# A change to a kernel

A Trainium2 kernel in raw Bass. Each change is traced through the code before it is run; then its result is given, and at the end why.

## The inputs

The reference program's inputs, by name, type and shape:

~~~text
L0_attn_x: float32 [4, 256, 256]
L0_attn_w_qkv: float32 [256, 768]
L0_attn_q_scale: float32 [16]
L0_attn_k_scale: float32 [16]
L0_attn_norm1_w: float32 [256]
L0_attn_norm2_w: float32 [256]
L0_attn_gg_w1: float32 [256, 64]
L0_attn_gg_w2: float32 [64, 1]
L0_attn_w_o: float32 [256, 256]
L0_attn_mem_w1: float32 [256, 1024]
L0_attn_mem_w2: float32 [1024, 256]
L0_attn_ffn_w1: float32 [256, 682]
L0_attn_ffn_w3: float32 [256, 682]
L0_attn_ffn_w2: float32 [682, 256]
L0_ffn_W_up: float32 [256, 256]
L0_ffn_W_down: float32 [256, 256]
L0_ffn_W_gate: float32 [8, 256]
L0_ffn_W_expert: float32 [256, 256]
L1_attn_W_DKV_w: float32 [64, 256]
L1_attn_W_DKV_b: float32 [64]
L1_attn_W_UK_w: float32 [2048, 64]
L1_attn_W_UK_b: float32 [2048]
L1_attn_W_UV_w: float32 [2048, 64]
L1_attn_W_UV_b: float32 [2048]
L1_attn_W_KR_w: float32 [64, 128]
L1_attn_W_KR_b: float32 [64]
L1_attn_W_DQ_w: float32 [192, 256]
L1_attn_W_DQ_b: float32 [192]
L1_attn_W_UQ_w: float32 [2048, 192]
L1_attn_W_UQ_b: float32 [2048]
L1_attn_W_QR_w: float32 [64, 128]
L1_attn_W_QR_b: float32 [64]
L1_attn_W_O_w: float32 [256, 2048]
L1_attn_W_O_b: float32 [256]
L1_ffn_gate_w: float32 [16, 256]
L1_ffn_w1: float32 [16, 352, 256]
L1_ffn_w2: float32 [16, 256, 176]
L1_ffn_shared_w1: float32 [704, 256]
L1_ffn_shared_w2: float32 [256, 352]
~~~

## The kernel

This version passes the check below. Parts that the changes do not touch are left out, as marked.

~~~python
from contextlib import ExitStack
import numpy as np
import concourse.bass as bass
from concourse import mybir
F32 = mybir.dt.float32
R32 = mybir.dt.float32r
BF16 = mybir.dt.bfloat16
I32 = mybir.dt.int32
ALU = mybir.AluOpType
ACT = mybir.ActivationFunctionType
AX_X = mybir.AxisListType.X
T = 1024
NT = T // 128
SLOT = 832
NRAW = 3
NPART = 4
NMORE = 3
LAG = 5
NEG = -1.0e30
SM_OFF = {}
_at = 0
for _name, _n in (("ident", 128), ("cos", 32), ("sin", 32), ("qs", 16), ("ks", 16), ("dk", 2), ("dq", 2),
# ... lines 23 to 25 left out
SM_N = _at
CHUNKS = [("qkv0", 832, True), ("qkv1", 832, True)]
# ... lines 28 to 35 left out
CH_OFF = {}
# ... lines 37 to 40 left out
W_N = _at
class Engine:
    def __init__(self, sem):
        self.sem, self.count, self.todo, self.seen = sem, 0, [], {}
    def wait(self, *tokens):
        for sem, value in tokens:
            if self.seen.get(id(sem), 0) < value:
                self.seen[id(sem)] = value
                self.todo.append(lambda e, s=sem, v=value: e.wait_ge(s, v))
    def op(self, f, *tokens, signal=True):
        self.wait(*tokens)
        if signal:
            self.count += 1
            self.todo.append(lambda e: f(e).then_inc(self.sem, 1))
            return (self.sem, self.count)
        self.todo.append(f)
        return None
    def dma(self, out, in_, sem, value, *tokens):
        self.wait(*tokens)
        self.todo.append(lambda e: e.dma_start(out, in_).then_inc(sem, 16))
        return (sem, value)
    def play(self, e):
        for f in self.todo:
            f(e)
class Slot:
    def __init__(self, *parts):
        self.parts, self.free = parts, ()
class Ring:
    def __init__(self, slots):
        self.slots, self.at = slots, 0
    def take(self):
        s = self.slots[self.at % len(self.slots)]
        self.at += 1
        assert s.free is not None
        free, s.free = s.free, None
        return s, free
def build(nc, x, w, sm, sel, out):
    outer = ExitStack()
    with outer:
        def sb(name, shape, dt=F32, ctx=outer):
            return ctx.enter_context(nc.sbuf_tensor(name, shape, dt))
        def semaphore(name):
            return outer.enter_context(nc.semaphore(name))
        banks = [outer.enter_context(nc.psum_tensor(f"ps{i}", [128, 512], F32)) for i in range(8)]
        bank_free = [()] * 8
        def bank_ring(ids):
            r = Ring([Slot(banks[i]) for i in ids])
            for s, i in zip(r.slots, ids):
                s.free = bank_free[i]
            return r
        def ring_done(r, ids):
            for s, i in zip(r.slots, ids):
                bank_free[i] = s.free
        pe = Engine(semaphore("s_pe"))
        dve = Engine(semaphore("s_dve"))
        act = Engine(semaphore("s_act"))
        pool = Engine(semaphore("s_pool"))
        sp = Engine(semaphore("s_sp"))
        XO = sb("XO", [128, NT, 256])
        X1 = sb("X1", [128, NT, 256])
        NB = sb("NB", [128, NT, 256])
        AO = sb("AO", [128, NT, 256])
        AT = (sb("ATh", [128, 2, T], R32), sb("ATl", [128, 2, T], R32))
        BT = (sb("BTh", [128, 2, T], R32), sb("BTl", [128, 2, T], R32))
        SM = sb("SM", [128, SM_OFF["mask0"][0]])
        sm_ = lambda n: SM[:, SM_OFF[n][0]:SM_OFF[n][1]]
        ident = sm_("ident")
        raws = [(sb(f"wr{i}", [128, SLOT]), semaphore(f"s_w{i}")) for i in range(NRAW)]
        parts = [(sb(f"wh{i}", [128, SLOT], R32), sb(f"wl{i}", [128, SLOT], R32)) for i in range(NPART)]
        NTW = (sb("NTh", [128, 8, 256], R32), sb("NTl", [128, 8, 256], R32))
        MTW = (sb("MTh", [128, 2, 1024], R32), sb("MTl", [128, 2, 1024], R32))
        RTW = (sb("RTh", [128, 2, 16], R32), sb("RTl", [128, 2, 16], R32))
# ... lines 113 to 122 left out
        s_in = semaphore("s_in")
        s_sm = semaphore("s_sm")
        s_out = semaphore("s_out")
        xv = x.rearrange("(t p) d -> p t d", p=128)
        s_x2 = semaphore("s_x2")
# ... lines 128 to 132 left out
        slots = [[b, (), len(CHUNKS)] for b in parts]
        def more_slots(bufs, last, token):
            slots.extend([b, token, index[last]] for b in bufs)
            pump()
# ... lines 137 to 168 left out
        def chunk(name):
            i = index[name]
            if CHUNKS[i][2]:
                hi, lo = slot_of[i][0]
                return hi, lo, split_done[i]
            return raws[i % NRAW][0], None, loaded[i]
        def chunk_done(name, token):
            i = index[name]
            if CHUNKS[i][2]:
                slot_of[i][1:] = [(token,), slot_of[i][2], i]
            else:
                raw_read[i] = token
            pump()
# ... lines 182 to 184 left out
        s_mk = semaphore("s_mk")
        masks = AO[:, :, :].rearrange("p t d -> p (t d)")[:, 0:896]
        t_mk = sp.dma(masks, sm[:, n_early:], s_mk, 16)
        def mm3(o, terms, *tokens, first=True, last=True, skip=False, signal=True):
            n = len(terms)
            pe.wait(*tokens)
            t = None
            for i, ((lh, ll), (rh, rl)) in enumerate(terms):
                for c, (a, b) in enumerate(((lh, rh), (lh, rl), (ll, rh))):
                    fin = i == n - 1 and c == 2
                    t = pe.op(lambda e, a=a, b=b, s=(first and i == 0 and c == 0), p=(last and fin):
                              e.matmul(o, a, b, start=s, stop=p, skip_group_check=skip), signal=fin and signal)
            return t
        def split_from(hi, lo, src, *tokens, scale=None):
            if scale is None:
                a = act.op(lambda e: e.copy(hi, src), *tokens)
                return dve.op(lambda e: e.tensor_tensor(lo, src, hi.bitcast(F32), ALU.subtract), a)
            a = act.op(lambda e: e.activation(hi, src, ACT.Copy, scale=scale), *tokens)
            return dve.op(lambda e: e.scalar_tensor_tensor(out=lo, in0=src, scalar=scale, in1=hi.bitcast(F32),
                                                           op0=ALU.mult, op1=ALU.subtract), a)
        def turn(src, dst, ring, half, ready, free=(), scale=None):
            done = []
            for k in range(2):
# ... lines 208 to 218 left out
            return done[-1]
        def tilemean(src, half, ready):
            for c in range(4):
                t = half * 4 + c
                a = dve.op(lambda e, t=t: e.bn_stats(st[:, t, :], src[:, t, :]), ready[c], signal=True)
                a = dve.op(lambda e, t=t: e.bn_aggr(mv[:, t, :], st[:, t, :]), a)
            return a
        def rsqrt_small(o, i, *tokens):
            n = i.shape[-1]
            return pool.op(lambda e: e.tensor_tensor(o, i, negh[:, 0:n], ALU.pow), t_negh, *tokens)
        def rsqrt_newton(y, v, hx, tmp, *tokens):
            dve.op(lambda e: e.tensor_scalar(hx, v, -0.5, None, ALU.mult), *tokens)
            d = dve.op(lambda e: e.tensor_scalar(y.bitcast(I32), v.bitcast(I32), -0.5, 1597463007.0, ALU.mult, ALU.add))
            for _ in range(3):
                d = dve.op(lambda e: e.tensor_tensor(tmp, y, y, ALU.mult), d)
                d = dve.op(lambda e: e.tensor_tensor(tmp, tmp, hx, ALU.mult), d)
                d = dve.op(lambda e: e.scalar_tensor_tensor(out=y, in0=tmp, scalar=1.5, in1=y, op0=ALU.add,
                                                            op1=ALU.mult), d)
            return d
        def layernorm(src, dst, half, ready, free=()):
            a = tilemean(src, half, ready)
            hs = slice(half * 4, half * 4 + 4)
            a = dve.op(lambda e: e.tensor_scalar(ve[:, hs], mv[:, hs, 1], 1e-5, None, ALU.add), a)
            p = rsqrt_small(rs[:, hs], ve[:, hs], a)
            out_ = []
            for c in range(4):
                t = half * 4 + c
                out_.append(dve.op(lambda e, t=t: e.tensor_scalar(dst[:, t, :], src[:, t, :], mv[:, t, 0:1],
                                   rs[:, t:t + 1], ALU.subtract, ALU.mult), p, *free))
            return out_
        l0 = ExitStack()
        VK = sb("VK", [128, NT, 16 * 33], ctx=l0)
        QKT = sb("QKT", [128, 4, T], ctx=l0)
        KB = [sb("KB0", [128, 8, 256], ctx=l0)]
# ... lines 253 to 266 left out
        CT = sb("CT", [128, 2, 2, 16], ctx=lq)
        ST = sb("ST", [128, 2, 2, 16], ctx=lq)
# ... lines 269 to 333 left out
        def first_norm(half):
            hs = slice(half * 4, half * 4 + 4)
            xn[half] = layernorm(XO, X1, half, [t_x[half]] * 4)
            a = dve.op(lambda e, hs=hs: e.tensor_tensor(v2[:, hs], rs[:, hs], rs[:, hs], ALU.mult))
            a = dve.op(lambda e, hs=hs: e.tensor_tensor(v2[:, hs], v2[:, hs], mv[:, hs, 1], ALU.mult), a)
            a = dve.op(lambda e, hs=hs: e.tensor_scalar(v2[:, hs], v2[:, hs], 1e-6, None, ALU.add), a)
            p = rsqrt_small(r2[:, hs], v2[:, hs], a)
            rd0[half] = [dve.op(lambda e, t=t: e.tensor_scalar(NB[:, t, :], X1[:, t, :], r2[:, t:t + 1], None, ALU.mult), p,
                                xn[half][t % 4]) for t in range(half * 4, half * 4 + 4)]
        def first_turn(half):
            t_h[half] = turn(NB, AT, ring4, half, rd0[half], scale=sm_("nw")[:, 0:2])
# ... lines 345 to 351 left out
        def project(t):
# ... lines 353 to 365 left out
            QK, QS = s1.parts[0], s2.parts[0]
# ... lines 367 to 381 left out
        def head_norms(b):
            cs = slice(b * 64, b * 64 + 64)
            d = dve.op(lambda e: e.tensor_scalar(sso[:, cs], sso[:, cs], 1.0 / 16, 1e-6, ALU.mult, ALU.add), t_sq[2 * b + 1])
            t_rope[2 * b] = t_rope[2 * b + 1] = rsqrt_newton(rq[:, cs], sso[:, cs], hx[:, :], ntmp[:, :], d)
            ag = act.op(lambda e: e.activation(gt[:, 2 * b:2 * b + 2], gz[:, 2 * b:2 * b + 2], ACT.Tanh, scale=0.5),
                        t_gz[2 * b + 1])
            held[("g", b)] = dve.op(lambda e: e.scalar_tensor_tensor(out=gq[:, 2 * b:2 * b + 2], in0=gt[:, 2 * b:2 * b + 2],
                                    scalar=1.0, in1=sm_("dk"), op0=ALU.add, op1=ALU.mult), ag)
        def rotate(t):
# ... lines 391 to 393 left out
            QK, QS, QR = s1.parts[0], s2.parts[0], s3.parts[0]
# ... lines 395 to 409 left out
        def rotated(t):
            tt = t % 2
            s1, s2, s3, dc, pq = held[t]
            QS, QR = s2.parts[0], s3.parts[0]
# ... lines 414 to 454 left out
        ring_done(ring4, (4, 5, 6, 7))
        lq_end = (last_of(pe), last_of(act), last_of(dve), last_of(pool))
        lq.close()
        KB.append(sb("KB1", [128, 8, 256], ctx=l0))
        P0 = [sb(f"P0{i}", [128, 4, 128], ctx=l0) for i in range(2)]
        P1 = [sb(f"P1{i}", [128, 2, 256], ctx=l0) for i in range(3)]
        SS = [sb(f"SS{i}", [128, 512], ctx=l0) for i in range(2)]
        PT = [sb(f"PT{i}", [128, 512], ctx=l0) for i in range(3)]
        t_cb = act.op(lambda e: e.copy(identb[:, :], ident), t_sm)
        t_cb = act.op(lambda e: e.copy(mb0[:, :], masks[:, 0:512]), t_mk)
        t_cb = act.op(lambda e: e.copy(mb1[:, :], masks[:, 512:896]))
        for b in P1:
            t_p1z = pool.op(lambda e, b=b: e.memset(b[:, :, 0:64], 0.0), *lq_end)
        rS, rT, rO, rM = bank_ring((0, 1, 2)), bank_ring((3, 4)), bank_ring((5, 6)), bank_ring((7,))
        pr0 = Ring([Slot(b) for b in P0])
        pr1 = Ring([Slot(b) for b in P1])
        ssr = Ring([Slot(b) for b in SS])
        ptr = Ring([Slot(b) for b in PT])
        for r in (pr0, pr1, ssr, ptr):
            for s in r.slots:
                s.free = lq_end
        mxr = Ring([Slot(mx[:, i, :]) for i in range(6)])
        rcr = Ring([Slot(rc[:, i, :], rg[:, i, :]) for i in range(4)])
        kbr = Ring([Slot(b) for b in KB])
        kbr.slots[1].free = lq_end
        units = []
        for b in range(4):
# ... lines 482 to 487 left out
        def make_kb(b, g):
            s, fr = kbr.take()
            for h in range(8):
                eng = dve if h % 2 else pool
                tk = eng.op(lambda e, h=h, s=s: e.tensor_scalar(
                    s.parts[0][:, h, :], QKT[:, 2 + g, b * 256:(b + 1) * 256], sm_("mh")[:, h:h + 1], 0.0,
                    ALU.mult, ALU.add), t_qkt[2 * b], t_qkt[2 * b + 1], *fr)
                if h == 6:
                    tp = tk
            kb_now[(b, g)] = (s, (tp, tk))
        def scores(u):
            b, g, qt, h0, nh = u
            kb, tk = kb_now[(b, g)]
            s, fr = rS.take()
            bk = s.parts[0]
            n = 512 if qt == 0 else 384
            cols = slice(0, 128) if qt == 0 else slice(64, 256)
            pe.op(lambda e: e.matmul(bk[:, 0:n], QKT[:, g, b * 256 + qt * 128:b * 256 + qt * 128 + 128],
                                     kb.parts[0][:, h0:h0 + nh, cols], start=True, stop=False), *tk, *fr, signal=False)
            p = pe.op(lambda e: e.matmul(bk[:, 0:n], identb[:, :], (mb0 if qt == 0 else mb1)[:, :], start=False,
                                         stop=True), t_cb)
            if h0 + nh == 8 and qt == 1:
                kb.free = (p,)
            sm1, fm = mxr.take()
            m = sm1.parts[0]
            v = bk[:, 0:n].rearrange("p (h k) -> p h k", h=nh)
            d1 = dve.op(lambda e: e.tensor_reduce(m[:, 0:nh], v, AX_X, ALU.max), p, *fm)
            s2, f2 = ssr.take()
            d2 = dve.op(lambda e: e.tensor_tensor(s2.parts[0][:, 0:n].rearrange("p (h k) -> p h k", h=nh), v,
                                                  m[:, 0:nh].unsqueeze(2).to_broadcast([128, nh, n // nh]),
                                                  ALU.subtract), d1, *f2)
            s.free = (d2,)
            sm1.free = (d2,)
            s3, f3 = (pr0 if qt == 0 else pr1).take()
            dst = s3.parts[0][:, :, :] if qt == 0 else s3.parts[0][:, :, 64:256]
            a = act.op(lambda e: e.activation(dst, s2.parts[0][:, 0:n].rearrange("p (h k) -> p h k", h=nh), ACT.Exp),
                       d2, *f3)
            s2.free = (a,)
            return s3, a
        def turns(u, s3, a):
            b, g, qt, h0, nh = u
            s, fr = rT.take()
            bk = s.parts[0]
            pf = s3.parts[0][:, :, :].rearrange("p h k -> p (h k)")
            for c in range(4):
                p = pe.op(lambda e, c=c: e.transpose(bk[:, c * 128:(c + 1) * 128], pf[:, c * 128:(c + 1) * 128], ident),
                          a, t_p1z, *fr, signal=c == 3)
            s3.free = (p,)
            s4, f4 = ptr.take()
            a = act.op(lambda e: e.copy(s4.parts[0][:, :], bk[:, :]), p, *f4)
            s.free = (a,)
            return s4, a
        obank = {}
        def weigh(u, s4, a):
            b, g, qt, h0, nh = u
            t = 2 * b + qt
            if h0 == 0:
                obank[(b, g, qt)] = rO.take()
            so, fo = obank[(b, g, qt)]
            bk = so.parts[0]
            for i in range(nh):
                h = h0 + i
                o = bk[:, h * 33:(h + 1) * 33]
                H = 8 * g + h
                if qt == 0:
                    p = pe.op(lambda e, o=o, i=i, H=H: e.matmul(o, s4.parts[0][:, i * 128:(i + 1) * 128], vk4[:, t, H, :],
                              start=True, stop=True), a, t_v[t], t_ones, t_vk[t], *fo, signal=i == nh - 1)
                else:
                    for k in range(2):
                        p = pe.op(lambda e, o=o, i=i, k=k, H=H: e.matmul(
                            o, s4.parts[0][:, (2 * i + k) * 128:(2 * i + k + 1) * 128], vk4[:, t - 1 + k, H, :],
                            start=k == 0, stop=k == 1), a, t_v[t], t_ones, t_vk[t], *fo,
                            signal=i == nh - 1 and k == 1)
            s4.free = (p,)
            if h0 + nh < 8:
                return
            o3 = bk[:, 0:264].rearrange("p (h e) -> p h e", h=8)
            sr, fr = rcr.take()
            c1, c2 = sr.parts
            d = dve.op(lambda e: e.reciprocal(c1, o3[:, :, 32]), p, *fr)
            d1 = dve.op(lambda e: e.tensor_scalar(c2, c1, sm_("dq")[:, qt:qt + 1], None, ALU.mult), d)
            hd = slice(g * 128, g * 128 + 128)
            d2 = dve.op(lambda e: e.tensor_tensor(AO[:, t, hd].rearrange("p (h d) -> p h d", d=16), o3[:, :, 0:16],
# ... lines 571 to 578 left out
        def o_project(t, ring):
            hi, lo, tw = chunk("wo")
            s, fr = ring.take()
            b = s.parts[0]
            ts_ = slice(t * 128, (t + 1) * 128)
            p = mm3(b[:, 0:256], [((BT[0][:, k, ts_], BT[1][:, k, ts_]), (hi[:, k * 256:k * 256 + 256], lo[:, k * 256:k * 256 + 256]))
                                  for k in range(2)], tw, t_at[t // 4], *fr)
            t_ow[t] = act.op(lambda e: e.copy(AO[:, t, :], b[:, 0:256]), p)
            s.free = (t_ow[t],)
            if t == NT - 1:
                chunk_done("wo", p)
        def turn_qm(half, ring):
            t_qm[half] = turn(NB, AT, ring, half, t_ao[half * 4:half * 4 + 4])
        def turn_at(half, ring):
            t_at[half] = turn(AO, BT, ring, half, t_ao[half * 4:half * 4 + 4])
        fill = {29: lambda: turn_qm(0, rM), 31: lambda: turn_at(0, rM)}
        for t in range(4):
            fill[33 + 2 * t] = lambda t=t: o_project(t, rM)
        make_kb(0, 0)
        s_out_, t_out_ = {}, {}
        n = len(units)
        for i in range(n + 3):
            if 0 <= i - 2 < n:
                t_out_[i - 2] = turns(units[i - 2], *s_out_[i - 2])
            if i < n:
                if i % 6 == 3 and i // 6 + 1 < 8:
                    j = i // 6 + 1
                    make_kb(j // 2, j % 2)
# ... lines 607 to 609 left out
            if i in fill:
                fill[i]()
        ring_done(rS, (0, 1, 2))
        ring_done(rT, (3, 4))
        ring_done(rO, (5, 6))
        ring_done(rM, (7,))
        l0_end = (last_of(pe), last_of(act), last_of(dve), last_of(pool))
        l0.close()
        mlp = ExitStack()
        T1 = [sb(f"T1{i}", [128, 512], ctx=mlp) for i in range(2)]
        T2 = [sb(f"T2{i}", [128, 512], ctx=mlp) for i in range(2)]
        HH = [(sb(f"HHh{i}", [128, 512], R32, ctx=mlp), sb(f"HHl{i}", [128, 512], R32, ctx=mlp)) for i in range(3)]
        t1r = Ring([Slot(b) for b in T1])
        t2r = Ring([Slot(b) for b in T2])
        hr = Ring([Slot(*b) for b in HH])
        for r in (t1r, t2r, hr):
            for s in r.slots:
                s.free = l0_end
        more_slots([(sb(f"xh{i}", [128, SLOT], R32, ctx=mlp), sb(f"xl{i}", [128, SLOT], R32, ctx=mlp)) for i in range(NMORE)],
                   "down", l0_end)
        def run_mlp(names, gated, ring, xin, ready, before=(), after=lambda half: (), combine=None, lag=LAG, wait_for=1, at={}):
            n = len(names)
            yfree = [bank_free[i] for i in range(4)]
            pend, pieces, tail = [], list(before), {}
            ytok = [None] * NT
            def down(j, half, hslot, th):
                hi, lo, _ = chunk(names[j])
                o = 512 if gated else 256
                for c in range(4):
                    t = half * 4 + c
                    tk = mm3(ybank(t), [((hslot.parts[0][:, c * 128:(c + 1) * 128], hslot.parts[1][:, c * 128:(c + 1) * 128]),
                                         (hi[:, o:o + 256], lo[:, o:o + 256]))], th, *(yfree[t // 2] if j == 0 else ()),
                             first=(j == 0 and t % 2 == 0), last=j == n - 1, skip=True, signal=c == 3 or j == n - 1)
                    ytok[t] = tk
                hslot.free = (tk,)
# ... lines 645 to 650 left out
            def step(j, half):
# ... lines 652 to 654 left out
                got = []
                cc = combine is not None and j >= 3
                if cc:
                    sc, fc = ring.take()
                    pc = combine(sc.parts[0], j - 3, sl, *fc)
                for part in range(2 if gated else 1):
                    sg, fg = ring.take()
                    o = part * 256
                    pg = mm3(sg.parts[0][:, :], [((hi[:, o + k * 128:o + k * 128 + 128], lo[:, o + k * 128:o + k * 128 + 128]),
                                                  xs[k]) for k in range(2)], tw, ready[half], *fg)
                    got.append((sg, pg))
                s1, f1 = t1r.take()
                s2, f2 = t2r.take()
                A, B = s1.parts[0], s2.parts[0]
# ... lines 669 to 672 left out
                if gated:
                    su, pu = got[1]
                    u = su.parts[0]
                    d = dve.op(lambda e: e.tensor_tensor(B[:, :], A[:, :], u[:, :], ALU.mult), a, pu, *f2)
                    su.free = (d,)
                    s1.free = (d,)
                    if cc:
                        d = dve.op(lambda e, c=sc.parts[0]: e.tensor_tensor(B[:, :], B[:, :], c[:, :], ALU.mult), d, pc)
                        sc.free = (d,)
                else:
                    d = dve.op(lambda e: e.scalar_tensor_tensor(out=B[:, :], in0=A[:, :], scalar=1.0, in1=A[:, :],
                                                                op0=ALU.add, op1=ALU.mult), a, *f2)
                    s1.free = (d,)
                s3, f3 = hr.take()
                th = split_from(s3.parts[0][:, :], s3.parts[1][:, :], B[:, :], d, *f3)
                s2.free = (th,)
                pend.append((j, half, s3, th))
# ... lines 690 to 711 left out
        def ybank(t):
            return banks[t // 2][:, (t % 2) * 256:(t % 2) * 256 + 256]
        ring4 = bank_ring((4, 5, 6, 7))
        turn_qm(1, ring4)
        def second_half():
            turn_at(1, ring4)
            for t in range(4, 8):
                o_project(t, ring4)
        t_x1, t_xo, t_x, t_x2 = [None] * NT, [None] * NT, [None] * NT, [None] * NT
        t_hf, t_hm = [None, None], [None, None]
        def after_mem(half, y):
            def one(t):
                s1, f1 = t1r.take()
                A = s1.parts[0]
                a = act.op(lambda e: e.activation(A[:, 0:256], ybank(t), ACT.Tanh, scale=0.5), y[t | 1], *f1)
                bank_free[t // 2] = (a,)
                d = dve.op(lambda e: e.scalar_tensor_tensor(out=A[:, 0:256], in0=A[:, 0:256], scalar=1.0,
                           in1=AO[:, t, :], op0=ALU.add, op1=ALU.mult), a, t_ow[t])
                d = dve.op(lambda e: e.scalar_tensor_tensor(out=X1[:, t, :], in0=A[:, 0:256], scalar=0.5,
                           in1=X1[:, t, :], op0=ALU.mult, op1=ALU.add), d)
                s1.free = (d,)
                t_x1[t] = d
            def pair(c):
                one(half * 4 + c)
                one(half * 4 + c + 1)
            def norm():
                hs = slice(half * 4, half * 4 + 4)
                a = tilemean(X1, half, t_x1[half * 4:half * 4 + 4])
                a = dve.op(lambda e: e.tensor_tensor(v2[:, hs], mv[:, hs, 0], mv[:, hs, 0], ALU.mult), a)
                a = dve.op(lambda e: e.scalar_tensor_tensor(out=v2[:, hs], in0=v2[:, hs], scalar=1e-6,
                           in1=mv[:, hs, 1], op0=ALU.add, op1=ALU.add), a)
                p = rsqrt_small(r2[:, hs], v2[:, hs], a)
                norm.rd = [dve.op(lambda e, t=t: e.tensor_scalar(NB[:, t, :], X1[:, t, :], r2[:, t:t + 1], None, ALU.mult),
                                  p, t_qm[1]) for t in range(half * 4, half * 4 + 4)]
            def turned():
                for t in range(half * 4, half * 4 + 4):
                    t_xo[t] = pool.op(lambda e, t=t: e.tensor_tensor(XO[:, t, :], XO[:, t, :], X1[:, t, :], ALU.add),
                                      t_x1[t])
                t_hf[half] = turn(NB, BT, ring4, half, norm.rd, scale=sm_("nw")[:, 2:4])
# ... lines 751 to 754 left out
        def after_ffn(half, y):
            def add():
                for t in range(half * 4, half * 4 + 4):
                    t_x[t] = dve.op(lambda e, t=t: e.tensor_tensor(XO[:, t, :], XO[:, t, :], ybank(t), ALU.add),
                                    y[t | 1], t_xo[t])
                    bank_free[t // 2] = (t_x[t],)
            def norm():
                norm.rd = layernorm(XO, NB, half, t_x[half * 4:half * 4 + 4], free=(t_hf[half],))
            def turned():
                t_hn[half] = turn(NB, AT, ring4, half, norm.rd)
            return [add, norm, turned] + ([lambda: up(0), lambda: expert(0), lambda: ffn_down(0)] if half == 0 else [])
        t_r = [None, None]
        lg = [None] * NT
        t_rw = [None, None]
        t_hl = [None, None]
        def up(half):
            hi, lo, tw = chunk("up")
            sl = slice(half * 512, half * 512 + 512)
            for m in range(2):
                s, fr = ring4.take()
                b = s.parts[0]
                p = mm3(b[:, :], [((hi[:, m * 256 + k * 128:m * 256 + k * 128 + 128], lo[:, m * 256 + k * 128:m * 256 + k * 128 + 128]),
                                   (AT[0][:, k, sl], AT[1][:, k, sl])) for k in range(2)], tw, t_hn[half], *fr)
                a = act.op(lambda e, b=b, m=m: e.activation(BT[0][:, m, sl], b[:, :], ACT.Relu), p)
                d = dve.op(lambda e, b=b, m=m: e.scalar_tensor_tensor(
                    out=BT[1][:, m, sl], in0=b[:, :], scalar=0.0, in1=BT[0][:, m, sl].bitcast(F32), op0=ALU.max,
                    op1=ALU.subtract), a)
                s.free = (d,)
            t_r[half] = d
            if half == 1:
                chunk_done("up", p)
        def expert(half):
            hi, lo, tw = chunk("exp")
            for t in range(half * 4, half * 4 + 4):
                s, fr = ring4.take()
                b = s.parts[0]
                ts_ = slice(t * 128, (t + 1) * 128)
                p = mm3(b[:, 0:264], [((AT[0][:, k, ts_], AT[1][:, k, ts_]), (hi[:, k * 264:k * 264 + 264], lo[:, k * 264:k * 264 + 264]))
                                      for k in range(2)], tw, t_hn[half], *fr)
                d = dve.op(lambda e, b=b, t=t: e.max(top[:, t, :], b[:, 256:264]), p)
                lg[t] = act.op(lambda e, b=b, t=t: e.copy(AO[:, t, :], b[:, 0:256]), d)
                s.free = (lg[t],)
            if half == 1:
                chunk_done("exp", p)
            h = slice(half * 4, half * 4 + 4)
            d = dve.op(lambda e: e.tensor_tensor(e2[:, 0, h], top[:, h, 1], top[:, h, 0], ALU.subtract), d)
            a = act.op(lambda e: e.activation(e2[:, 1, h], e2[:, 0, h], ACT.Exp), d)
            d = dve.op(lambda e: e.tensor_scalar(e2[:, 2, h], e2[:, 1, h], 1.0, None, ALU.add), a)
# ... lines 803 to 805 left out
        def ffn_down(half):
            hi, lo, tw = chunk("down")
            for t in range(half * 4, half * 4 + 4):
                s, fr = ring4.take()
                b = s.parts[0]
                ts_ = slice(t * 128, (t + 1) * 128)
                p = mm3(b[:, 0:256], [((BT[0][:, k, ts_], BT[1][:, k, ts_]), (hi[:, k * 256:k * 256 + 256], lo[:, k * 256:k * 256 + 256]))
                                      for k in range(2)], tw, t_r[half], *fr)
                d = dve.op(lambda e, t=t: e.scalar_tensor_tensor(out=XO[:, t, :], in0=AO[:, t, :], scalar=e2[:, 0, t:t + 1],
# ... lines 815 to 820 left out
        def next_norm(half):
            next_norm.rd = layernorm(XO, NB, half, t_x2[half * 4:half * 4 + 4], free=(t_hn[half],))
        rest = run_mlp([f"ffn{j}" for j in range(6)], True, ring4, BT, t_hf, before=rest, after=after_ffn)
        next_norm(0)
        rd_l = [next_norm.rd, None]
        rest[0]()
        rest[1]()
        t_hl[0] = turn(NB, AT, ring4, 0, rd_l[0])
        mlp_end = (last_of(pe), last_of(act), last_of(dve), last_of(pool))
        mlp.close()
        l1 = ExitStack()
        QH = [(sb(f"QHh{i}", [128, 8, 256], R32, ctx=l1), sb(f"QHl{i}", [128, 8, 256], R32, ctx=l1)) for i in range(2)]
        UT = (sb("UTh", [128, 8, 256], R32, ctx=l1), sb("UTl", [128, 8, 256], R32, ctx=l1))
        CD = (sb("CDh", [128, T], R32, ctx=l1), sb("CDl", [128, T], R32, ctx=l1))
        x1f = X1[:, :, :].rearrange("p t d -> p (t d)")
        aof = AO[:, :, :].rearrange("p t d -> p (t d)")
        CF = x1f[:, 0:1024]
        CN = x1f[:, 1024:1536].rearrange("p (t c) -> p t c", t=NT)
        rr = sb("rr", [128, NT, 16], ctx=l1)
        rrs = sb("rrs", [128, NT, 16], ctx=l1)
        PB = [sb(f"PB{i}", [128, 4, 256], ctx=l1) for i in range(3)]
        PN = [aof[:, i * 512:i * 512 + 512] for i in range(4)]
# ... lines 843 to 845 left out
        SC = float(1.0 / np.sqrt(128.0))
        def latent(half, m, ring):
            hi, lo, tw = chunk("proj")
            sl = slice(half * 512, half * 512 + 512)
            s, fr = ring.take()
            b = s.parts[0]
            p = mm3(b[:, :], [((hi[:, k * 384 + m * 128:k * 384 + m * 128 + 128], lo[:, k * 384 + m * 128:k * 384 + m * 128 + 128]),
                               (AT[0][:, k, sl], AT[1][:, k, sl])) for k in range(2)], tw, t_hl[half], *fr)
            ho, lo2 = (CD[0][:, sl], CD[1][:, sl]) if m == 0 else (BT[0][:, m - 1, sl], BT[1][:, m - 1, sl])
            a = act.op(lambda e: e.activation(ho, b[:, :], ACT.Identity, bias=cb[:, m:m + 1]), p, *mlp_end)
            d = dve.op(lambda e: e.scalar_tensor_tensor(
                out=lo2, in0=b[:, :], scalar=cb[:, m:m + 1], in1=ho.bitcast(F32), op0=ALU.add, op1=ALU.subtract), a)
            if m == 0:
                d = dve.op(lambda e: e.tensor_scalar(CF[:, sl], b[:, :], cb[:, 0:1], None, ALU.add))
                t_c[half] = d
            s.free = (d,)
            t_cq[half] = d
            if half == 1 and m == 2:
                chunk_done("proj", p)
        def latent_rest(half, ring):
            s, fr = ring.take()
            b = s.parts[0]
            for c in range(4):
                p = pe.op(lambda e, c=c: e.transpose(b[:, c * 64:c * 64 + 64],
                          CF[0:64, half * 512 + c * 128:half * 512 + (c + 1) * 128], ident[0:64, 0:64]), t_c[half], *fr)
            hs = slice(half * 4, half * 4 + 4)
            for c in range(4):
                t = half * 4 + c
                ts_ = slice(t * 128, (t + 1) * 128)
                p = mm3(b[:, 256 + c * 16:256 + (c + 1) * 16], [((BT[0][:, k, ts_], BT[1][:, k, ts_]),
                        (RTW[0][:, k, :], RTW[1][:, k, :])) for k in range(2)], t_cq[half], fuse.done)
            t_cn[half] = act.op(lambda e: e.copy(CN[:, hs, :], b[:, 0:256].rearrange("p (t c) -> p t c", c=64)), p)
            a = dve.op(lambda e: e.tensor_copy(rr[:, hs, :], b[:, 256:320].rearrange("p (t h) -> p t h", h=16)), t_cn[half])
            t_rr[half] = dve.op(lambda e: e.tensor_scalar(rrs[:, hs, :], rr[:, hs, :], SC, None, ALU.mult), a)
            s.free = (a,)
        rS = bank_ring((0, 1, 2, 3))
        pbr = Ring([Slot(b) for b in PB])
        pnr = Ring([Slot(b) for b in PN])
        smr = Ring([Slot(sml[:, i, :]) for i in range(4)])
        qhr = Ring([Slot(*q) for q in QH])
        for r in (pbr, smr, qhr):
            for s in r.slots:
                s.free = mlp_end
        qh = {}
        tq = {}
        def latent_q(b, j2, ring=None):
            if j2 == 0:
                qh[b] = qhr.take()
            sq, fq = qh[b]
            s, fr = (ring or rM).take()
            bk = s.parts[0]
            bs_ = slice(b * 256, b * 256 + 256)
            for i in range(2):
                j = 2 * j2 + i
                p = mm3(bk[:, i * 256:i * 256 + 256], [((MTW[0][:, k, j * 128:j * 128 + 128], MTW[1][:, k, j * 128:j * 128 + 128]),
                        (BT[0][:, k, bs_], BT[1][:, k, bs_])) for k in range(2)], t_cq[b // 2], fuse.done, *fr)
            t = split_from(sq.parts[0][:, 2 * j2:2 * j2 + 2, :].rearrange("p j n -> p (j n)"),
                           sq.parts[1][:, 2 * j2:2 * j2 + 2, :].rearrange("p j n -> p (j n)"), bk[:, :], p, *fq)
            s.free = (t,)
            tq[(b, j2)] = t
        def l1_scores(b, j):
            sq, _ = qh[b]
            got = []
            for i in range(2):
                o = 64 * i
                s, fr = rS.take()
                bk = s.parts[0]
                kv = [c[o:o + 64, b * 256:b * 256 + 256] for c in CD]
                for qt in range(2):
                    p = mm3(bk[:, qt * 256:qt * 256 + 256], [(tuple(q[o:o + 64, j, qt * 128:qt * 128 + 128] for q in sq.parts), kv)],
                            tq[(b, j // 2)], t_c[b // 2], *fr)
                got.append((s, bk[:, :].rearrange("p (q k) -> p q k", q=2), p))
            if j == 7:
                sq.free = (p,)
            return got
        def l1_exp(b, j, got):
            ss, fs = smr.take()
            m = ss.parts[0]
            m4 = lambda c: m[:, 4 * c:4 * c + 4]
            for i, (_, v, p) in enumerate(got):
                d = dve.op(lambda e, i=i, v=v: e.tensor_reduce(m[:, 2 * i:2 * i + 2], v, AX_X, ALU.max), p, *fs)
            rv, rsv = (a[:, 2 * b:2 * b + 2, 2 * j:2 * j + 2].rearrange("p t h -> p h t") for a in (rr, rrs))
            m3 = lambda c: m4(c).rearrange("p (h t) -> p h t", h=2)
            d = dve.op(lambda e: e.tensor_tensor(m3(1), m3(0), rv, ALU.add), d, t_rr[b // 2])
            d = dve.op(lambda e: e.scalar_tensor_tensor(out=m3(2), in0=m3(1), scalar=-SC, in1=rsv, op0=ALU.mult,
                                                        op1=ALU.add), d)
            sp_, fp = pbr.take()
            P = sp_.parts[0]
            for i, (s, v, _) in enumerate(got):
                for qt in range(2):
                    c = 2 * i + qt
                    a = act.op(lambda e, c=c, qt=qt, v=v: e.activation(P[:, c, :], v[:, qt, :], ACT.Exp, bias=m[:, 8 + c:9 + c],
                                                                       scale=SC, accum_out=m[:, 12 + c:13 + c]), d, *fp)
                s.free = (a,)
            return ss, sp_, a
        def l1_norm(ss, sp_, a):
            m, P = ss.parts[0], sp_.parts[0]
            d = dve.op(lambda e: e.reciprocal(m[:, 16:20], m[:, 12:16]), a)
            ready = []
            for c in range(4):
                t = pool.op(lambda e, c=c: e.tensor_scalar(P[:, c, :], P[:, c, :], m[:, 16 + c:17 + c], 1.0, ALU.mult,
                                                           ALU.mult), d)
                if c % 2:
                    ready.append(t)
            ss.free = (t,)
            return sp_, ready
        def l1_turns(b, j, sp_, ready):
            P = sp_.parts[0]
            got = []
            for i in range(2):
                s, fr = rT.take()
                bk = s.parts[0]
                for kc in range(2):
                    for qt in range(2):
                        p = pe.op(lambda e, kc=kc, qt=qt, bk=bk, i=i: e.transpose(
                            bk[:, kc * 256 + qt * 128:kc * 256 + qt * 128 + 128],
                            P[:, 2 * i + qt, kc * 128:kc * 128 + 128], ident), ready[i], *fr, signal=kc == 1 and qt == 1)
                s4, f4 = pnr.take()
                a = act.op(lambda e, s4=s4, bk=bk: e.copy(s4.parts[0], bk[:, :]), p, *f4)
                s.free = (a,)
                got.append((s4, a))
            sp_.free = (p,)
            return got
        ut_free = [mlp_end]
        ut_tok = {}
        def l1_weigh(b, j, got):
            s, fr = rU.take()
            bk = s.parts[0]
            for i, (s4, a) in enumerate(got):
                o = 64 * i
                for kc in range(2):
                    p = pe.op(lambda e, kc=kc, o=o, s4=s4: e.matmul(bk[o:o + 64, 0:256], CN[:, 2 * b + kc, :],
                              s4.parts[0][:, kc * 256:kc * 256 + 256], start=kc == 0, stop=kc == 1),
                              a, t_cn[b // 2], *fr, signal=kc == 1)
                s4.free = (p,)
            return s, p
        def l1_keep(b, j, s, p):
            ut_tok[b] = split_from(UT[0][:, j, :], UT[1][:, j, :], s.parts[0][:, 0:256], p, *ut_free[0])
            s.free = (ut_tok[b],)
        t_x3 = [None] * NT
        def l1_out(b):
            s, fr = rM.take()
            bk = s.parts[0]
            for qt in range(2):
                qs_ = slice(qt * 128, qt * 128 + 128)
                p = mm3(bk[:, qt * 256:qt * 256 + 256], [((UT[0][:, j, qs_], UT[1][:, j, qs_]),
                        (NTW[0][:, j, :], NTW[1][:, j, :])) for j in range(8)], ut_tok[b], *fr)
            ut_free[0] = (p,)
            v = XO[:, 2 * b:2 * b + 2, :]
            d = dve.op(lambda e: e.tensor_tensor(v, v, bk[:, :].rearrange("p (t n) -> p t n", t=2), ALU.add), p)
            s.free = (d,)
            t_x3[2 * b] = t_x3[2 * b + 1] = dve.op(lambda e: e.tensor_tensor(
                v, v, bout[:, :].unsqueeze(1).to_broadcast([128, 2, 256]), ALU.add), d, fuse.bias)
        t_h4 = [None, None]
        rd4 = [None, None]
        def last_norm(half):
            rd4[half] = layernorm(XO, NB, half, t_x3[half * 4:half * 4 + 4], free=(t_hl[half],))
        def last_turn(half, ring):
            t_h4[half] = turn(NB, AT, ring, half, rd4[half], free=(t_cq[1],))
        latent(0, 0, rS)
        rest[2]()
        latent(0, 1, rS)
        latent(0, 2, rS)
        up(1)
        latent_rest(0, rS)
        expert(1)
        latent_q(0, 0, rS)
        ffn_down(1)
        next_norm(1)
        rd_l[1] = next_norm.rd
        latent_q(0, 1, rS)
        ring_done(ring4, (4, 5, 6, 7))
        rT, rU, rM = bank_ring((4, 5)), bank_ring((6,)), bank_ring((7,))
        for s in pnr.slots:
            s.free = (last_of(dve),)
        def turn1(k):
            s, fr = rM.take()
            bk = s.parts[0]
            for c in range(4):
                t = pe.op(lambda e, c=c: e.transpose(bk[:, c * 128:(c + 1) * 128], NB[:, 4 + c, k * 128:(k + 1) * 128],
                                                     ident), rd_l[1][c], *fr, signal=c == 3)
            t_hl[1] = split_from(AT[0][:, k, 512:1024], AT[1][:, k, 512:1024], bk[:, :], t)
            s.free = (t_hl[1],)
        fill = {(0, 0): [lambda: latent_q(0, 2)], (0, 1): [lambda: latent_q(0, 3)], (0, 2): [lambda: turn1(0)],
                (0, 3): [lambda: turn1(1)], (0, 4): [lambda: latent(1, 0, rM)],
                (0, 5): [lambda: latent(1, 1, rM)], (0, 6): [lambda: latent(1, 2, rM)],
                (0, 7): [lambda: latent_rest(1, rM)],
                (2, 5): [lambda: last_norm(0)], (2, 7): [lambda: last_turn(0, rM)]}
        for b in range(3):
            for j2 in range(4):
                fill.setdefault((b, 4 + j2), []).append(lambda b=b, j2=j2: latent_q(b + 1, j2))
        us = [(b, j) for b in range(4) for j in range(8)]
        n1 = len(us)
        so_, to_ = {}, {}
        for i in range(n1 + 6):
            if 0 <= i - 3 < n1:
                to_[i - 3] = l1_turns(*us[i - 3], *so_[i - 3])
            if 0 <= i - 4 < n1:
                to_[i - 4] = l1_weigh(*us[i - 4], to_[i - 4])
            if 0 <= i - 1 < n1:
                so_[i - 1] = l1_norm(*l1_exp(*us[i - 1], so_[i - 1]))
            if 0 <= i - 5 < n1 and us[i - 5][1] == 7:
                l1_out(us[i - 5][0])
            if 0 <= i - 4 < n1:
                l1_keep(*us[i - 4], *to_[i - 4])
            if i < n1:
                for f in fill.get(us[i], ()):
                    f()
                so_[i] = l1_scores(*us[i])
        ring_done(rS, (0, 1, 2, 3))
        ring_done(rT, (4, 5))
        ring_done(rU, (6,))
        ring_done(rM, (7,))
        l1_end = (last_of(pe), last_of(act), last_of(dve), last_of(pool))
        l1.close()
        m1 = ExitStack()
        T1 = [sb(f"U1{i}", [128, 512], ctx=m1) for i in range(2)]
        T2 = [sb(f"U2{i}", [128, 512], ctx=m1) for i in range(3)]
        HH = [(sb(f"VVh{i}", [128, 512], R32, ctx=m1), sb(f"VVl{i}", [128, 512], R32, ctx=m1)) for i in range(3)]
        SELf = sb("SELf", [32, 22 * 128], ctx=m1)
        SELr = sb("SELr", [32, 22 * 128], R32, ctx=m1)
        CTr = sb("CTr", [32, T], R32, ctx=m1)
        pr = sb("pr", [128, NT, 24], ctx=m1)
        rp = sb("rp", [128, NT, 24], ctx=m1)
        tp8 = sb("tp8", [128, NT, 8], ctx=m1)
        nm = sb("nm", [128, 4, NT], ctx=m1)
        chr_ = sb("chr", [128, NT, 16], R32, ctx=m1)
        cl = sb("cl", [128, NT, 32], ctx=m1)
        t1r = Ring([Slot(b) for b in T1])
        t2r = Ring([Slot(b) for b in T2])
        hr = Ring([Slot(*b) for b in HH])
        for r in (t1r, t2r, hr):
            for s in r.slots:
                s.free = l1_end
        s_sel = semaphore("s_sel")
        t_sel = sp.dma(SELf[:, :], sel, s_sel, 16, *l1_end)
        t_sel = pool.op(lambda e: e.tensor_scalar(SELr[:, :], SELf[:, :], 1.0, 0.0, ALU.mult, ALU.add), t_sel)
        ring4 = bank_ring((4, 5, 6, 7))
        t_ct = [None, None]
        t_pad = dve.op(lambda e: e.memset(pr[:, :, 16:24], -1.0), *l1_end)
        gates = {}
        def gate(half):
            hi, lo, tw = chunk("gate")
            s, fr = ring4.take()
            for c in range(4):
                ts_ = slice((half * 4 + c) * 128, (half * 4 + c + 1) * 128)
                p = mm3(s.parts[0][:, c * 16:(c + 1) * 16], [((AT[0][:, k, ts_], AT[1][:, k, ts_]),
                        (hi[:, k * 16:k * 16 + 16], lo[:, k * 16:k * 16 + 16])) for k in range(2)], tw, t_h4[half], *fr)
            if half == 1:
                chunk_done("gate", p)
            g3 = s.parts[0][:, 0:64].rearrange("p (t h) -> p t h", h=16)
            hs = slice(half * 4, half * 4 + 4)
            d = dve.op(lambda e: e.tensor_reduce(nm[:, 0, hs], g3, AX_X, ALU.max), p)
            d = dve.op(lambda e: e.tensor_tensor(pr[:, hs, 0:16], g3, nm[:, 0, hs].unsqueeze(2).to_broadcast([128, 4, 16]),
                                                 ALU.subtract), d)
            s.free = (d,)
            gates[half] = act.op(lambda e: e.activation(pr[:, hs, 0:16], pr[:, hs, 0:16], ACT.Exp), d)
        def route(half):
# ... lines 1104 to 1117 left out
            gates[half] = dve.op(lambda e: e.tensor_tensor(cl[:, hs, 16:32], cl[:, hs, 16:32], chr_[:, hs, :].bitcast(F32),
                                                           ALU.subtract), d)
        def spread(half):
            s, fr = ring4.take()
            for c in range(4):
                p = pe.op(lambda e, c=c: e.transpose(s.parts[0][0:32, c * 128:(c + 1) * 128],
                          cl[:, half * 4 + c, :], ident), gates[half], *fr)
            t_ct[half] = act.op(lambda e: e.copy(CTr[:, half * 512:half * 512 + 512], s.parts[0][0:32, :]), p)
            s.free = (t_ct[half],)
        def combine(b, j, sl, *fr):
            return pe.op(lambda e: e.matmul(b[:, :], SELr[:, j * 128:(j + 1) * 128], CTr[:, sl], start=True, stop=True),
                         t_sel, t_ct[sl.start // 512], *fr)
        ov = out.rearrange("(t p) d -> p t d", p=128)
        sent = []
        def after_moe(half, y):
            def one(c):
                t = half * 4 + c
                d = dve.op(lambda e: e.tensor_tensor(XO[:, t, :], XO[:, t, :], ybank(t), ALU.add), y[t | 1])
                sent.append(sp.dma(ov[:, t, :], XO[:, t, :], s_out, 16 * len(sent) + 16, d))
            return [lambda c=c: one(c) for c in range(4)]
        last_norm(1)
        gate(0)
        last_turn(1, ring4)
        route(0)
        rest = run_mlp([f"moe{j}" for j in range(25)], True, ring4, AT, t_h4, after=after_moe, combine=combine, lag=2,
                       before=[lambda: gate(1)], at={(1, 0): lambda: route(1), (2, 0): lambda: spread(0),
                                                     (0, 1): lambda: spread(1)})
# ... lines 1145 to 1148 left out
        with nc.Block() as block:
            @block.sync
            def _(e):
                sp.play(e)
            @block.tensor
            def _(e):
                pe.play(e)
            @block.vector
            def _(e):
                dve.play(e)
            @block.scalar
            def _(e):
                act.play(e)
            @block.gpsimd
            def _(e):
                pool.play(e)
def last_of(engine):
    return (engine.sem, engine.count)
def _layout(i):
    f = np.float32
    a = {k: np.asarray(v) for k, v in i.items()}
    def kmajor(m):
        return m.reshape(-1, 128, m.shape[-1]).transpose(1, 0, 2).reshape(128, -1)
    def pad(m, n, axis):
        w = [(0, 0)] * m.ndim
        w[axis] = (0, n - m.shape[axis])
        return np.pad(m, w)
# ... lines 1176 to 1203 left out
    s1 = a["L1_ffn_shared_w1"].T
    sg, su, sd = pad(s1[:, 0:352], 384, 1), pad(s1[:, 352:704], 384, 1), pad(a["L1_ffn_shared_w2"].T, 384, 0)
    g, u, dn = np.concatenate([sg, g], 1), np.concatenate([su, u], 1), np.concatenate([sd, dn], 0)
    for j in range(25):
        s = slice(j * 128, j * 128 + 128)
# ... lines 1209 to 1211 left out
    def put(name, v):
        sm[:, SM_OFF[name][0]:SM_OFF[name][1]] = v
# ... lines 1214 to 1216 left out
    fr = (np.arange(256, dtype=f)[:, None] * inv[None, :]).astype(f).astype(np.float64)
    fr = np.concatenate([fr, fr], 1)
# ... lines 1219 to 1241 left out
    put("mask0", np.tile(m0, (1, 4)))
    put("mask1", np.tile(m1, (1, 2)))
# ... lines 1244 to 1248 left out
def kernel(**inputs):
    import concourse.bacc as _bacc
    from concourse import mybir as _mybir
    from concourse.bass_utils import run_bass_kernel_spmd as _run
    nc = _bacc.Bacc("TRN2", target_bir_lowering=False, num_devices=1)
    arrays = {f"in_{k}": np.ascontiguousarray(v) for k, v in _layout(inputs).items()}
    args = [nc.dram_tensor(k, v.shape, _mybir.dt.from_np(v.dtype), kind="ExternalInput").ap() for k, v in arrays.items()]
    o = nc.dram_tensor("out_dram", (T, 256), F32, kind="ExternalOutput").ap()
    build(nc, *args, o)
    r = _run(nc, [arrays], core_ids=[0])
    return r.results[0]["out_dram"].reshape(4, 256, 256)
~~~

## The check

Each version is built for the chip and then run in the instruction-level simulator with its race detector on. The run must end, and the outputs must be finite and agree with the reference within bounds. A version can fail by a data race, a semaphore race, a deadlock, NaN or inf, wrong values, a read of memory that it has not written, or a refusal by the build. The simulator fills memory that was never written with NaN and refuses most reads of bytes that still belong to an earlier tile.

## Change 1, to the kernel above

~~~diff
--- before.py
+++ after.py
@@ -966,34 +966,36 @@
                 got.append((s4, a))
             sp_.free = (p,)
             return got
-        ut_free = [mlp_end]
-        ut_tok = {}
         def l1_weigh(b, j, got):
             s, fr = rU.take()
             bk = s.parts[0]
             for i, (s4, a) in enumerate(got):
                 o = 64 * i
                 for kc in range(2):
-                    p = pe.op(lambda e, kc=kc, o=o, s4=s4: e.matmul(bk[o:o + 64, 0:256], CN[:, 2 * b + kc, :],
+                    p = pe.op(lambda e, kc=kc, o=o, s4=s4: e.matmul(bk[o:o + 64, :], CN[:, 2 * b + kc, :],
                               s4.parts[0][:, kc * 256:kc * 256 + 256], start=kc == 0, stop=kc == 1),
                               a, t_cn[b // 2], *fr, signal=kc == 1)
                 s4.free = (p,)
             return s, p
-        def l1_keep(b, j, s, p):
-            ut_tok[b] = split_from(UT[0][:, j, :], UT[1][:, j, :], s.parts[0][:, 0:256], p, *ut_free[0])
-            s.free = (ut_tok[b],)
+        def l1_keep_hi(s, p):
+            su, fr = utr.take()
+            return s, su, act.op(lambda e: e.copy(su.parts[0], s.parts[0]), p, *fr)
+        def l1_keep_lo(s, su, a):
+            s.free = (dve.op(lambda e: e.tensor_tensor(su.parts[1], s.parts[0], su.parts[0].bitcast(F32), ALU.subtract), a),)
+            return su, s.free[0]
         t_x3 = [None] * NT
-        def l1_out(b):
-            s, fr = rM.take()
-            bk = s.parts[0]
+        def l1_out(b, j, su, ready):
             for qt in range(2):
                 qs_ = slice(qt * 128, qt * 128 + 128)
-                p = mm3(bk[:, qt * 256:qt * 256 + 256], [((UT[0][:, j, qs_], UT[1][:, j, qs_]),
-                        (NTW[0][:, j, :], NTW[1][:, j, :])) for j in range(8)], ut_tok[b], *fr)
-            ut_free[0] = (p,)
+                p = mm3(banks[7][:, qt * 256:qt * 256 + 256], [((su.parts[0][:, qs_], su.parts[1][:, qs_]),
+                        (NTW[0][:, j, :], NTW[1][:, j, :]))], ready, *(bank_free[7] if j == 0 else ()),
+                        first=j == 0 and qt == 0, last=j == 7, skip=True)
+            su.free = (p,)
+            return p
+        def l1_add(b, p):
             v = XO[:, 2 * b:2 * b + 2, :]
-            d = dve.op(lambda e: e.tensor_tensor(v, v, bk[:, :].rearrange("p (t n) -> p t n", t=2), ALU.add), p)
-            s.free = (d,)
+            d = dve.op(lambda e: e.tensor_tensor(v, v, banks[7][:, :].rearrange("p (t n) -> p t n", t=2), ALU.add), p)
+            bank_free[7] = (d,)
             t_x3[2 * b] = t_x3[2 * b + 1] = dve.op(lambda e: e.tensor_tensor(
                 v, v, bout[:, :].unsqueeze(1).to_broadcast([128, 2, 256]), ALU.add), d, fuse.bias)
         t_h4 = [None, None]
@@ -1015,7 +1017,13 @@
         rd_l[1] = next_norm.rd
         latent_q(0, 1, rS)
         ring_done(ring4, (4, 5, 6, 7))
-        rT, rU, rM = bank_ring((4, 5)), bank_ring((6,)), bank_ring((7,))
+        rT = rM = bank_ring((4, 5))
+        rU = Ring([Slot(banks[6][:, i * 256:i * 256 + 256]) for i in range(2)])
+        for s in rU.slots:
+            s.free = bank_free[6]
+        utr = Ring([Slot(UT[0][:, i, :], UT[1][:, i, :]) for i in range(8)])
+        for s in utr.slots:
+            s.free = mlp_end
         for s in pnr.slots:
             s.free = (last_of(dve),)
         def turn1(k):
@@ -1030,32 +1038,38 @@
                 (0, 3): [lambda: turn1(1)], (0, 4): [lambda: latent(1, 0, rM)],
                 (0, 5): [lambda: latent(1, 1, rM)], (0, 6): [lambda: latent(1, 2, rM)],
                 (0, 7): [lambda: latent_rest(1, rM)],
-                (2, 5): [lambda: last_norm(0)], (2, 7): [lambda: last_turn(0, rM)]}
+                (2, 6): [lambda: last_norm(0)], (3, 0): [lambda: last_turn(0, rM)]}
         for b in range(3):
             for j2 in range(4):
                 fill.setdefault((b, 4 + j2), []).append(lambda b=b, j2=j2: latent_q(b + 1, j2))
         us = [(b, j) for b in range(4) for j in range(8)]
         n1 = len(us)
         so_, to_ = {}, {}
-        for i in range(n1 + 6):
-            if 0 <= i - 3 < n1:
+        for i in range(n1 + 8):
+            unit = lambda d: 0 <= i - d < n1
+            if unit(3):
                 to_[i - 3] = l1_turns(*us[i - 3], *so_[i - 3])
-            if 0 <= i - 4 < n1:
-                to_[i - 4] = l1_weigh(*us[i - 4], to_[i - 4])
-            if 0 <= i - 1 < n1:
-                so_[i - 1] = l1_norm(*l1_exp(*us[i - 1], so_[i - 1]))
-            if 0 <= i - 5 < n1 and us[i - 5][1] == 7:
-                l1_out(us[i - 5][0])
-            if 0 <= i - 4 < n1:
-                l1_keep(*us[i - 4], *to_[i - 4])
-            if i < n1:
+            if unit(5):
+                to_[i - 5] = l1_keep_hi(*to_[i - 5])
+            if unit(1):
+                so_[i - 1] = l1_exp(*us[i - 1], so_[i - 1])
+            if unit(2):
+                so_[i - 2] = l1_norm(*so_[i - 2])
+            if unit(5):
+                to_[i - 5] = l1_keep_lo(*to_[i - 5])
+            if unit(7) and us[i - 7][1] == 7:
+                l1_add(us[i - 7][0], to_[i - 7])
+            if unit(0):
                 for f in fill.get(us[i], ()):
                     f()
                 so_[i] = l1_scores(*us[i])
+            if unit(4):
+                to_[i - 4] = l1_weigh(*us[i - 4], to_[i - 4])
+            if unit(6):
+                to_[i - 6] = l1_out(*us[i - 6], *to_[i - 6])
         ring_done(rS, (0, 1, 2, 3))
         ring_done(rT, (4, 5))
-        ring_done(rU, (6,))
-        ring_done(rM, (7,))
+        bank_free[6] = tuple(t for s in rU.slots for t in s.free)
         l1_end = (last_of(pe), last_of(act), last_of(dve), last_of(pool))
         l1.close()
         m1 = ExitStack()
~~~

### Trace

1. Hunks in order.
   - `l1_weigh`: the output becomes `bk[o:o + 64, :]`.
   - `l1_keep` is split into `l1_keep_hi` (ACT) and `l1_keep_lo` (DVE), using a ring `utr` over UT columns. `ut_free` and `ut_tok` go.
   - `l1_out` works on one `j` and accumulates in `banks[7]`. `l1_add` drains the bank and sets `bank_free[7]`.
   - Rings: `rT = rM = bank_ring((4, 5))`. `rU` has two slots, both halves of bank 6. `utr` has eight slots.
   - Fill: `last_norm(0)` moves to (2,6), `last_turn(0, rM)` to (3,0).
   - The loop is reordered and runs to `n1 + 8`. At the end `bank_free[6]` is joined from both slots.

2. Shapes. A `rU` slot holds `banks[6][:, i * 256:i * 256 + 256]`, so `bk[o:o + 64, :]` is [64, 256], the size written before. The copy to `su.parts[0]` is [128, 256] to `UT[0][:, i, :]`, also 256 wide. `s.parts[0]` is already an access pattern, which `e.copy` accepts. ACT and DVE may read PSUM. In `l1_keep_lo` only one input is PSUM; the other is the SBUF high part. These are legal.

3. Ring bookkeeping. Does any `take` meet `free is None`?
   - `rU`: at trip i the weigh handles unit i-4 and takes slot (i-4)%2. Its last user is unit i-6, whose `l1_keep_lo` ran at trip i-1. At trip 4 slot 0, at trip 5 slot 1, at trip 6 slot 0 again, freed by unit 0's keep at trip 5. No assertion.
   - `utr`: unit u takes at trip u+5, slot u%8. Unit u-8 released it in `l1_out` at trip u-2.
   - `rT`/`rM`: `turns`, `latent_q`, `latent`, `latent_rest`, `turn1` and `last_turn` each take and free inside the call, so sharing two slots is consistent.
   
   All three hold.

4. Accumulation in bank 7. `first=j == 0 and qt == 0` makes only the first matmul of a batch start. The Trainium skill's PSUM page says such a matmul clears the bits of the whole bank over its quadrants, so the qt=1 columns at j=0 find clear bits and overwrite, and j=1..7 add. Does any other group start in bank 7 meanwhile? `rM` no longer contains it, and `rS` is 0 to 3. For the next batch, `l1_out(b+1, 0)` is traced at trip 8(b+1)+6 = 8b+14. `l1_add(b)` is traced at trip 8b+7+7 = 8b+14 too, but earlier in the body, so `bank_free[7]` is already `(d,)` and the PE waits on it. At b=0 it holds what `ring_done(ring4, ...)` stored. The accumulation is sound.

5. Start flags in bank 6. Weigh of unit u+1 starts in the other half while unit u's data awaits draining. The start clears bits, not data, and unit u's group is already closed because MATMULs run in program order. Values survive.

6. Ordering in bank 6. Both slots share the bank and all four quadrants (o=0 and 64). Is the PE's weigh of unit i-4 kept apart from the reads of unit i-5 in the other half? The reads are `act.op(lambda e: e.copy(su.parts[0], s.parts[0]), p, *fr)` and the DVE subtract. The weigh's waits are `a, t_cn[b // 2], *fr`:
   - `fr` is the keep_lo token of unit i-6, not i-5;
   - `a` is the turns copy of unit i-4, traced at trip i-1.

   Take i=10: weigh(6) takes slot 0 and waits for keep_lo(4) and the copies of turns(6). Reads of unit 5, slot 1, are traced on ACT and DVE in trip 10, after those.

7. Could an earlier PE wait in trip 10 order them transitively? PE order there is turns(7), fill, scores(10), weigh(6).
   - turns(7) waits for the Pool scaling of unit 7, fed by exp(7) on ACT in trip 8, and for bank 4/5 copies.
   - scores(10) waits for `rS` banks freed by exp(8), ACT trip 9.
   - keep_hi(5) sits in ACT trip 10, after the copies of turns(7), which themselves wait for PE trip 10.
   - The first PE wait that covers keep_lo(5) is `l1_out(5)` in trip 11, or weigh(7) in trip 11.
   - At i=10, us[10] is (1,2), with no fill; so nothing extra intervenes.

   So weigh(6) writing columns 0:256 of bank 6 and keep_hi(5)/keep_lo(5) reading columns 256:512 are unordered.

8. Does disjointness of columns excuse it? The PSUM page states that two engines on one bank and quadrant at once collide, disjoint columns included, and that guarding must be by bank × quadrant rather than address. There is a second unordered pair: keep_hi(6) on ACT waits only for weigh(6)'s token and the `utr` slot, while keep_lo(5) on DVE may still be reading bank 6. On ACT's queue keep_hi(6) in trip 11 follows exp(9) in trip 10, which waits for DVE's work of l1_exp(9); keep_lo(5) comes after that DVE work, so it is not covered. At trip 11 the copies of turns(8) precede keep_hi(6); they need Pool after l1_norm(8)'s reciprocal, which DVE also issues before keep_lo(5). It stays unordered.

9. How the surrounding code treats shared banks. `latent_rest` makes its DVE copy of columns 256:320 wait on `t_cn[half]`, the ACT read of columns 0:256 of the same bank. `after_mem` and `after_ffn` wait on `y[t | 1]`, the bank's second half, before reading either half. These waits are needed only for bank exclusion.

10. Remaining places. `last_norm(0)` at (2,6) is i=22; `l1_add(1)` also falls at trip 22, before the fill, so `t_x3[2..3]` exist. `last_turn` follows at i=24. Final trips: unit 31 is weighed at 35, kept at 36, output at 37, added at 38; the range ends at 39, enough. `bank_free[6]` joins both slots, and `bank_free[7]` comes from the last add. No wait cycle appears: each consumer is traced after its producer.

11. Weighing. Values, rings and trip counts hold. In timing, ACT's copy may often finish during the PE's score matmuls, but no semaphore says so from the second weigh onward. An order-based detector should report PE against ACT or DVE on bank 6. The doubt is whether it tracks banks or only bytes. The forecast is a data race by PSUM bank conflict.

Verdict before the run: it fails with a data race (chance of passing: 24 in 100).

### Result

The version failed with a data race.

~~~text
PsumBankConflict: PSUM bank conflict (core 0): PE WRITE(ps6) and the earlier Activation READ(ps6) both use PSUM bank 6, partitions 0-31, and nothing orders them: the earlier instruction is Activation instruction #310 and engine PE is only synchronized with Activation instructions through #309.
Prior Instruction I-7649 : ACT TensorCopy out=[dt.float32r@UTh_set:[[2048, 128], [1, 256]]] in=[dt.float32@ps6_set:[[512, 128], [1, 256]]]  update:S[s_act]++1
Current Instruction I-2303 :  PE Matmult out=[dt.float32@ps6_set+256:[[512, 64], [1, 256]]] in=[dt.float32@AO_set+1024:[[2048, 128], [1, 256]], dt.float32@X1_set+1024:[[2048, 128], [1, 64]]] start_tensor_calc=True stop_tensor_calc=False tile_size=(128, 64) tile_position=(0, 0) 
~~~

## Trying a fix

Steps 6 to 8 found this fault. The matmul at ps6+256 is a unit-1 weigh, the copy to UTh offset 0 is keep_hi(0), Activation #310; PE is ordered only through #309. The weigh must also wait for the other half's latest `l1_keep_lo`, which orders both pairs.

~~~diff
--- before.py
+++ after.py
@@ -969,4 +969,5 @@
         def l1_weigh(b, j, got):
             s, fr = rU.take()
+            fr = fr + tuple(t for q in rU.slots if q.free is not None for t in q.free)
             bk = s.parts[0]
             for i, (s4, a) in enumerate(got):
~~~

At the weigh of unit u the other slot holds the token of keep_lo(u-1), traced earlier in the same trip, so PE waits for both reads, and keep_hi(u) follows through the weigh's token. Only the slot just taken has `free` None. Every added token is earlier in the trace, so no cycle arises. Bank 7, the UT ring and the moved fills show no further conflict; a hidden one is the remaining risk. Chance of passing: 88 in 100.

The patched version passed the check.

The pass confirms that the added wait, once the other half's last drain is in it, closes the reported conflict and leaves nothing else that the check reports; the patched version was not run on a chip. It cures the fault with no more order than bank 6 needs. It gives up the overlap of a unit's weigh with the previous unit's drain, so the second slot buys none. For unit 0 the other slot holds only the initial `bank_free[6]`.

## Why change 1 failed

The deciding rule is in the message and the Trainium skill's PSUM page: exclusion goes by bank and quadrant. The page measured errors and wrong data for a TensorE write against a ScalarE read, so on a chip where the two overlap in time the run could raise the error and the copy read wrong data. Before the change, the one slot of `rU = bank_ring((6,))` made each weigh wait for the previous unit's `l1_keep`.

The trace in hindsight. The forecast was right. Steps 6 to 8 decided it. The trace ran trip 10; the reported pair falls in trip 5, the second weigh, as step 11 allowed.

Step 9 is false in "needed only for bank exclusion": `t_cn[half]` is the sole token on the `rr` copy and also orders it behind the matmuls, and for odd `t`, `y[t | 1]` is `y[t]`, the data wait itself.

The result settles step 11's doubt: the checker tracks banks. The ACT-against-DVE read pair of step 8 was not reported; the patched version orders it, since its weigh waits for the previous `l1_keep_lo`.

To carry over. When a change divides one PSUM bank into several ring slots that share quadrants, check that any two accesses to those slots from different engines are ordered, reads as well as writes. The exclusion is by bank and quadrant, and a slot's own token does not cover the later accesses to the other slot.
